# A change to a kernel

A Trainium2 kernel in Tile for eight cores. Each change is traced through the code before it is run; then its result is given, and at the end why.

## The inputs

From the reference program:

~~~python
kernel_name = 'mk_adj_resnorm_d2_adj_512_242202'
~~~

The reference program's inputs, by name, type and shape, before any split over the cores:

~~~text
x: bfloat16 [4096, 512]
adj: bfloat16 [4096, 4096]
L0_gnn_weight: bfloat16 [512, 512]
L0_gnn_linear_i: bfloat16 [1, 8, 64]
L0_gnn_linear_j: bfloat16 [1, 8, 64]
L1_gnn_Wks: bfloat16 [8, 512, 64]
L1_gnn_Wqs: bfloat16 [8, 512, 64]
L1_gnn_Wvs: bfloat16 [8, 512, 64]
L1_gnn_Wo: bfloat16 [8, 64, 512]
~~~

## The kernel

This version passes the check below. Parts that the changes do not touch are left out, as marked.

~~~python
import concourse.bass as bass
from concourse import mybir
from concourse.masks import make_identity
from contextlib import ExitStack
A = mybir.AluOpType
F = mybir.ActivationFunctionType
AX = mybir.AxisListType
ET = mybir.EngineType
bf = mybir.dt.bfloat16
f32 = mybir.dt.float32
SAFE_A = 20.0
SAFE_N = 600.0
TRIP_N = 590.0
BIG = float(2.0 ** 100)
CH0 = 4
BK = 2048
def input_shard_spec():
    s = ("core_a", "core_b", "hbm")
    return {"x": (s, None), "adj": (s, None)}
def kernel(tc, ins, outs):
    nc = tc.nc
    x, adj, out = ins["x"], ins["adj"], outs[0]
    W = ins["L0_gnn_weight"]
# ... lines 24 to 30 left out
    with ctx:
# ... lines 32 to 34 left out
        psm = ctx.enter_context(tc.psum_pool(name="psm", bufs=1))
        def ps0(shape, dt, name):
            return psm.tile(shape, dt, name=name, tag="p0", bufs=8, offset=0)
        def ps(shape, dt, name):
            return psm.tile(shape, dt, name=name, tag="ps", bufs=3, offset=5 * BK)
        def psd(shape, dt, name):
            return psm.tile(shape, dt, name=name, tag="pm", bufs=2, offset=6 * BK)
        def psd3(shape, dt, name):
            return psm.tile(shape, dt, name=name, tag="pm3", bufs=3, offset=5 * BK)
        nc.scalar.preload_act_table_set("natural_log_exp_and_others")
        xs = const.tile([128, 4, 512], bf, name="xs")
        nc.sync.dma_start(out=xs[:], in_=x.rearrange("(t p) f -> p t f", p=128))
        Ws = const.tile([128, 4, 512], bf, name="Ws", tag="Ws")
        nc.scalar.dma_start(out=Ws[:], in_=W.rearrange("(k p) f -> p k f", p=128))
        lrow = const.tile([8, 128], bf, name="lrow")
        nc.scalar.dma_start(out=lrow[0:4, :], in_=li.rearrange("a h o -> (a h o)").rearrange("(c p) -> c p", p=128))
        nc.scalar.dma_start(out=lrow[4:8, :], in_=lj.rearrange("a h o -> (a h o)").rearrange("(c p) -> c p", p=128))
        adg = const.tile([128, 4], bf, name="adg")
# ... lines 53 to 56 left out
        adr = [big.tile([128, 4, 8, 256], bf, name=f"adr{c}", tag="akt", bufs=2) for c in range(2)]
        def load_adj(c):
            for it in range(4):
                nc.sync.dma_start(out=adr[c][:, it], in_=adj[it * 128:(it + 1) * 128, :].rearrange("p (r q) -> p r q", r=8)[:, :, c * 256:(c + 1) * 256])
        load_adj(0)
        ident = const.tile([128, 128], bf, name="ident")
# ... lines 63 to 66 left out
        neye = const.tile([128, 128], bf, name="neye")
        nc.vector.tensor_scalar(out=neye[:], in0=ident[:], scalar1=-1.0, scalar2=1.0, op0=A.mult, op1=A.add)
        bigI = const.tile([128, 128], bf, name="bigI")
        nc.vector.tensor_scalar(out=bigI[:], in0=ident[:], scalar1=BIG, scalar2=None, op0=A.mult)
        sel8 = const.tile([8, 8, 128], bf, name="sel8", tag="sm")
        nc.vector.tensor_copy(sel8[:], ident[0:8, 0:8].unsqueeze(2).to_broadcast([8, 8, 128]))
        sel2f = const.tile([128, 2], bf, name="sel2f")
# ... lines 74 to 76 left out
        ones = const.tile([128, 1], bf, name="ones")
        nc.vector.memset(ones[:], 1.0)
        epst = const.tile([128, 1], f32, name="epst")
        nc.vector.memset(epst[:], 1e-5)
        bias01 = const.tile([128, 1], f32, name="bias01")
        nc.vector.memset(bias01[:], 0.01)
        one1 = const.tile([128, 1], f32, name="one1")
        nc.vector.memset(one1[:], 1.0)
        bd = const.tile([128, 4, 16], bf, name="bd")
        nc.vector.memset(bd[:], 0.0)
        MT = [const.tile([128, 8, 512], bf, name=f"MT{t}") for t in range(4)]
        x1 = const.tile([128, 4, 512], f32, name="x1")
        wk = const.tile([128, 4, 8, 64], bf, name="wk")
        wq = const.tile([128, 4, 8, 64], bf, name="wq")
        wv = const.tile([128, 4, 8, 64], bf, name="wv")
        VPo = [const.tile([128, 528], bf, name=f"VPo{t}", tag="o1", bufs=4) for t in range(4)]
        VPd = [const.tile([128, 8, 65], bf, name=f"VPd{t}", tag="o2", bufs=4) for t in range(4)]
        VF = [const.tile([128, 8, 2, 65], bf, name=f"VF{t}", tag="vf", bufs=4) for t in range(4)]
        cf = [const.tile([128, 8, 8], f32, name=f"cf{t}") for t in range(4)]
        ncf = [const.tile([128, 8, 2], f32, name=f"ncf{t}") for t in range(4)]
        rsum = const.tile([128, 4, 2], f32, name="rsum")
        emp = const.tile([128, 4], f32, name="emp")
        blk = const.tile([128, 128], bf, name="blk")
# ... lines 100 to 102 left out
        flg = const.tile([1, 1], mybir.dt.int32, name="flg")
        bads = const.tile([128, 5], f32, name="bads")
        flo = const.tile([128, 8], bf, name="flo")
        nc.gpsimd.memset(flo[:], 0.0)
        fla = const.tile([128, 8, 8], bf, name="fla")
        vpd = nc.dram_tensor("v0_all", [4, 128, 8, 528], bf)
        mone = const.tile([128, 1], f32, name="mone")
        nc.vector.memset(mone[:], -1.0)
        xsm32 = const.tile([128, 68], f32, name="xsm")
        xsm = xsm32[:].bitcast(bf)
        xsa = const.tile([128, 8, 68], f32, name="xsa")
        xT = wrk.tile([128, 4, 512], bf, name="xT", tag="U")
        wl = const.tile([128, 4, 16], bf, name="wl")
        GB = big.tile([128, 8, 512], bf, name="GB", tag="geo", bufs=1)
        VP = [big.tile([128, 8, 528], bf, name=f"VP{t}", tag="vv", bufs=4) for t in range(4)]
        def rstd_of(mv):
            t = wrk.tile([128, 1], f32, name="lnv")
            nc.scalar.activation(t[:], mv[:, 1:2], F.Ln, bias=epst[:])
            r = wrk.tile([128, 1], f32, name="rstd")
            nc.scalar.activation(r[:], t[:], F.Exp, scale=-0.5)
            return r
        with tc.manual_schedule(engines={ET.PE, ET.DVE, ET.Activation}):
# ... lines 125 to 129 left out
            WT = wrk.tile([128, 4, 512], bf, name="WT", tag="U")
# ... lines 131 to 153 left out
            ee4 = wrk.tile([128, 4, 8], bf, name="ee4")
            cc4 = wrk.tile([128, 4, 8], bf, name="cc4")
            gg4 = wrk.tile([128, 4, 8], bf, name="gg4")
            uub4 = wrk.tile([128, 4, 8], bf, name="uub4")
            gT = wrk.tile([8, 512], bf, name="gT", tag="b1", bufs=4)
            def own_a():
                ap = ps0([128, 64], f32, "aps")
                for t in range(4):
                    for kt in range(4):
                        nc.tensor.matmul(ap[:, t * 16:(t + 1) * 16], xT[:, kt, t * 128:(t + 1) * 128], wl[:, kt, :], start=(kt == 0), stop=(kt == 3))
                ac = wrk.tile([128, 4, 16], f32, name="ac")
                nc.vector.tensor_scalar(out=ac[:].rearrange("p t c -> p (t c)"), in0=ap[:], scalar1=SAFE_A, scalar2=-SAFE_A, op0=A.min, op1=A.max)
                nc.scalar.activation(ee4[:], ac[:, :, 8:16], F.Exp)
                nc.scalar.activation(gg4[:], ac[:, :, 0:8], F.Exp, scale=0.8)
                nc.scalar.activation(cc4[:], ac[:, :, 8:16], F.Exp, scale=-0.8)
                nc.scalar.copy(xsm32[:, 4:68], ap[:])
            def own_mm(t):
                wpt[t] = ps0([128, 512], f32, "wps")
                for kt in range(4):
                    nc.tensor.matmul(wpt[t][:], xT[:, kt, t * 128:(t + 1) * 128], Ws[:, kt, :], start=(kt == 0), stop=(kt == 3))
            def own_val(t):
                v = VPo[t][:, 0:520].rearrange("p (h o) -> p h o", h=8)
                nc.vector.tensor_tensor(out=v[:, :, 0:64], in0=wpt[t][:].rearrange("p (h o) -> p h o", h=8), in1=ee4[:, t, :].unsqueeze(2).to_broadcast([128, 8, 64]), op=A.mult)
                nc.scalar.copy(v[:, :, 64:65], ee4[:, t, :].unsqueeze(2))
                nc.scalar.copy(VPo[t][:, 520:528], cc4[:, t, :])
            def own_u():
                uu = wrk.tile([128, 4, 8], f32, name="uu")
                nc.vector.tensor_tensor(out=uu[:], in0=gg4[:], in1=cc4[:], op=A.max)
                nc.vector.tensor_tensor(out=uub4[:], in0=uu[:], in1=adg[:].unsqueeze(2).to_broadcast([128, 4, 8]), op=A.mult)
            def own_g():
                gps = ps0([8, 512], bf, "gps")
                for t in range(4):
                    nc.tensor.transpose(gps[:, t * 128:(t + 1) * 128], gg4[:, t, :], ident[:])
                nc.vector.tensor_copy(gT[:], gps[:])
            def own_diag(t):
                nc.gpsimd.tensor_tensor(out=VPd[t][:], in0=VPo[t][:, 0:520].rearrange("p (h o) -> p h o", h=8), in1=uub4[:, t, :].unsqueeze(2).to_broadcast([128, 8, 65]), op=A.mult)
            def bcast_g(h, cp):
                gb = ps0([128, 512], f32, "gb")
                nc.tensor.matmul(gb[:], sel8[:, h, :], gT[:], start=True, stop=True)
                cp(GB[:, h, :], gb[:])
            def diag_zero(eng, pid, c):
                for it in range(4):
                    if it // 2 == c:
                        d = adr[c][:, it, bass.ds(pid, 1), (it % 2) * 128:(it % 2) * 128 + 128].squeeze(1)
                        eng.tensor_tensor(out=d, in0=d, in1=neye[:], op=A.mult)
            for it in range(4):
                if it == 0:
                    diag_zero(nc.gpsimd, pidp, 0)
                nc.gpsimd.tensor_scalar(out=adr[0][:, it], in0=adr[0][:, it], scalar1=-1.0, scalar2=1.0, op0=A.add, op1=A.mult)
            va_, sa_ = nc.vector.tensor_copy, nc.scalar.copy
            own_a()
            own_g()
# ... lines 206 to 210 left out
            own_mm(2)
            bcast_g(2, va_)
            bcast_g(3, sa_)
            own_val(2)
            own_mm(3)
            bcast_g(6, va_)
            bcast_g(7, sa_)
            own_val(3)
            bcast_g(4, sa_)
            bcast_g(5, va_)
            own_u()
            xps = ps0([128, 4], f32, "xps")
# ... lines 223 to 237 left out
        accA = [psm.tile([128, 512], f32, name=f"accA{i}", offset=i * BK) for i in range(4)]
        accB = psm.tile([128, 512], f32, name="accB", offset=4 * BK)
# ... lines 240 to 243 left out
        def mask_tiles(t, r0):
            tp = ps([128, 2, 512], bf, "tpm")
            for rr in range(2):
                for i in range(4):
                    nc.tensor.transpose(tp[:, rr, i * 128:(i + 1) * 128], adr[t // 2][:, i, r0 + rr, (t % 2) * 128:(t % 2) * 128 + 128], ident[:])
            nc.scalar.activation(MT[t][:, r0:r0 + 2, :], tp[:], F.Identity, bias=one1[:])
        def coef(t):
            nc.vector.tensor_copy(cf[t][:], VP[t][:, :, 520:528])
            nc.vector.tensor_scalar(out=ncf[t][:], in0=cf[t][:, :, CH0:CH0 + 2], scalar1=-1.0, scalar2=None, op0=A.mult)
        def vfac(t, q):
            vv = VP[t][:, :, CH0 * 65:(CH0 + 2) * 65].rearrange("p r (h o) -> p r h o", h=2)
            nc.gpsimd.tensor_tensor(out=VF[t][:, :, q, :], in0=vv[:, :, q, :], in1=VP[t][:, :, 520 + CH0 + q:521 + CH0 + q].to_broadcast([128, 8, 65]), op=A.mult)
        slots = {}
        hold = {}
        Us = {}
        def weights_c(n):
            t, r = n // 8, n % 8
            Wc = wrk.tile([128, 2, 512], bf, name="Wc", tag="Wc", bufs=3)
            for q, h in enumerate(chs):
                sc = ps([128, 512], f32, "sc")
                nc.tensor.matmul(sc[:], ident[:], GB[:, h, :], start=True, stop=False, skip_group_check=True)
                for i in range(4):
                    nc.tensor.matmul(sc[:, i * 128:(i + 1) * 128], adr[t // 2][:, i, r, (t % 2) * 128:(t % 2) * 128 + 128], bigI[:], start=False, stop=(i == 3), skip_group_check=True)
                nc.scalar.activation(Wc[:, q, :], sc[:], F.Relu, bias=ncf[t][:, r, q:q + 1])
                slots[n, h] = Wc[:, q, :]
        def weights_u(n):
            t, r = n // 8, n % 8
            Up = wrk.tile([128, 2, 512], bf, name="Up", tag="Up")
            for q in range(2):
                nc.vector.tensor_scalar(out=Up[:, q, :], in0=GB[:, ahs[q], :], scalar1=cf[t][:, r, ahs[q]:ahs[q] + 1], scalar2=None, op0=A.max)
            Wp = wrk.tile([128, 2, 512], bf, name="Wp", tag="Wp", bufs=3)
            nc.gpsimd.tensor_tensor(out=Wp[:], in0=Up[:], in1=MT[t][:, r, :].unsqueeze(1).to_broadcast([128, 2, 512]), op=A.mult)
            U = Us[n] = wrk.tile([128, 4, 512], bf, name="U", tag="U")
            for q in range(2, na):
                nc.vector.tensor_scalar(out=U[:, q - 2, :], in0=GB[:, ahs[q], :], scalar1=cf[t][:, r, ahs[q]:ahs[q] + 1], scalar2=None, op0=A.max)
            for q in range(2):
                slots[n, ahs[q]] = Wp[:, q, :]
        def weights_d(n):
            t, r = n // 8, n % 8
            U = Us.pop(n)
            Wd = wrk.tile([128, 4, 512], bf, name="Wd", tag="Wd")
            nc.vector.tensor_tensor(out=Wd[:, 0:na - 2, :], in0=U[:, 0:na - 2, :], in1=MT[t][:, r, :].unsqueeze(1).to_broadcast([128, na - 2, 512]), op=A.mult)
            for q in range(2, na):
                slots[n, ahs[q]] = Wd[:, q - 2, :]
        def av0(n, hs):
            t, r = n // 8, n % 8
            for h in hs:
                for i in range(4):
                    dst = accA[i][:, h * 65:(h + 1) * 65] if h < 7 else accB[:, i * 65:(i + 1) * 65]
                    nc.tensor.matmul(dst, slots[n, h][:, i * 128:(i + 1) * 128], VP[t][:, r, h * 65:(h + 1) * 65], start=(n == 0 and h == 7 and i == 0), stop=False, skip_group_check=True)
        def av0f(n):
            t, r = n // 8, n % 8
            for i in range(4):
                nc.tensor.matmul(accA[i][:, CH0 * 65:(CH0 + nC) * 65], MT[t][:, r, i * 128:(i + 1) * 128], VF[t][:, r, 0:nC, :], start=(n == 0), stop=False, skip_group_check=True)
        def adj1_prep(it):
            v = adr[1][:, it].rearrange("p r q -> p (r q)")
            nc.scalar.activation(v, v, F.Identity, bias=mone[:], accum_out=rsum[:, it, 1:2])
        def adj0_sum(it):
            v = adr[0][:, it].rearrange("p r q -> p (r q)")
            nc.scalar.activation(v, v, F.Identity, accum_out=rsum[:, it, 0:1])
        def load_w1():
            for d, sname in ((wk, Wks), (wq, Wqs), (wv, Wvs)):
                nc.vector.tensor_copy(d[:, :, 0, 0:1].squeeze(2), VP[3][:, 0, 520:524])
                for k in range(4):
                    nc.sync.dma_start(out=d[:, k], in_=sname[:, k * 128:(k + 1) * 128, :].rearrange("h p o -> p h o"))
        def mean_wh():
            xsf = wrk.tile([128, 8], f32, name="xsf")
            nc.vector.tensor_reduce(out=xsf[:], in_=xsa[:].bitcast(bf)[:, :, 0:8].rearrange("p r c -> p c r"), axis=AX.X, op=A.add)
            xsv = wrk.tile([128, 4], f32, name="xsv")
            nc.vector.tensor_tensor(out=xsv[:], in0=xsf[:, 0:4], in1=xsf[:, 4:8], op=A.add)
            xh = wrk.tile([128, 2, 4], bf, name="xh")
            nc.vector.tensor_scalar(out=xh[:, 0, :], in0=xsv[:], scalar1=1.0 / 4096, scalar2=None, op0=A.mult)
            nc.vector.scalar_tensor_tensor(out=xh[:, 1, :], in0=xsv[:], scalar=1.0 / 4096, in1=xh[:, 0, :], op0=A.mult, op1=A.subtract)
            xw = hold["xw"] = wrk.tile([128, 8, 128], bf, name="xw", tag="y", bufs=5)
            nc.vector.tensor_copy(xw[:], xh[:].rearrange("p a b -> p (a b)").unsqueeze(2).to_broadcast([128, 8, 128]))
        def mean_mm(s):
            mps = ps([128, 512], f32, "mps")
            for k in range(4):
                nc.tensor.matmul(mps[:], hold["xw"][:, s * 4 + k, :], Ws[:, k, :], start=(k == 0), stop=(k == 3))
            if s == 0:
                hold["meanB"] = const.tile([128, 512], f32, name="meanB", tag="sm")
                nc.scalar.copy(hold["meanB"][:], mps[:])
            else:
                nc.vector.tensor_tensor(out=hold["meanB"][:], in0=hold["meanB"][:], in1=mps[:], op=A.add)
        def empties():
            nc.vector.tensor_tensor(out=emp[:], in0=rsum[:, :, 0], in1=rsum[:, :, 1], op=A.add)
            nc.vector.tensor_tensor(out=emp[:], in0=emp[:], in1=adg[:], op=A.add)
            nc.vector.tensor_scalar(out=emp[:], in0=emp[:], scalar1=-4096.0, scalar2=None, op0=A.is_equal)
        def add_mean(i):
            me = wrk.tile([128, 512], bf, name="me", tag="b1", bufs=4)
            nc.scalar.activation(me[:], hold['meanB'][:], F.Identity, scale=emp[:, i:i + 1])
            nc.gpsimd.tensor_tensor(out=xs[:, i, :], in0=me[:], in1=xs[:, i, :], op=A.add)
# ... lines 336 to 342 left out
        for n in range(32):
# ... lines 344 to 375 left out
            if n == 23:
                wo = const.tile([128, 4, 512], bf, name="wo", tag="Ws")
# ... lines 378 to 390 left out
        dm2 = psm.tile([128, 512], f32, name="dm2", offset=7 * BK)
        def warm(k):
            for _ in range(k):
                nc.tensor.matmul(dm2[:], ident[:], MT[3][:, 7, :], start=True, stop=True)
        KT = [big.tile([128, 2, 8, 512], bf, name=f"KT{t}", tag="akt", bufs=2) for t in range(2)]
        VV = [big.tile([128, 8, 528], bf, name=f"VV{t}", tag="vv", bufs=4) for t in range(4)]
        KTo = [const.tile([128, 4, 128], bf, name=f"KTo{t}", tag="o1", bufs=4) for t in range(4)]
        QV = [const.tile([128, 1032], bf, name=f"QV{t}", tag="vf", bufs=4) for t in range(4)]
        VVo = [QV[t][:, 0:520] for t in range(4)]
        QT = [QV[t][:, 520:1032].rearrange("p (a b) -> p a b", a=4) for t in range(4)]
        VVd = [const.tile([128, 520], bf, name=f"VVd{t}", tag="o2", bufs=4) for t in range(4)]
        den = wrk.tile([128, 4, 8], f32, name="den")
        rd = wrk.tile([128, 4, 8], f32, name="rd")
        def dens(i):
            nc.vector.tensor_scalar(out=den[:, i, 0:7], in0=accA[i][:, 0:455].rearrange("p (h o) -> p h o", h=7)[:, :, 64:65].squeeze(2), scalar1=1e-30, scalar2=None, op0=A.max)
# ... lines 406 to 411 left out
        KR = wrk.tile([128, 4, 512], bf, name="KR", tag="U")
        QR = wrk.tile([128, 4, 512], bf, name="QR", tag="U")
        warm(13)
        X1T = wrk.tile([128, 4, 4, 128], bf, name="X1T", tag="Wd")
        y1s = [wrk.tile([128, 8, 64], f32, name="y1", tag="y", bufs=5) for i in range(4)]
        mvs = [wrk.tile([128, 2], f32, name=f"mv{i}") for i in range(4)]
        rss = [None] * 4
        x1bs = [None] * 4
        def stage_7(i):
            nc.scalar.activation(y1s[i][:, 7, :], accB[:, i * 65:i * 65 + 64], F.Identity, scale=rd[:, i, 7:8])
        def stage_a(i):
            va = accA[i][:, 0:455].rearrange("p (h o) -> p h o", h=7)
            nc.vector.tensor_tensor(out=y1s[i][:, 0:7, :], in0=va[:, :, 0:64], in1=rd[:, i, 0:7].unsqueeze(2).to_broadcast([128, 7, 64]), op=A.mult)
        def stage_a1(i):
            for h in range(7):
                nc.scalar.activation(y1s[i][:, h, :], accA[i][:, h * 65:h * 65 + 64], F.Identity, scale=rd[:, i, h:h + 1])
        def stage_b(i):
            (nc.gpsimd if i else nc.vector).tensor_tensor(out=x1[:, i, :], in0=y1s[i][:].rearrange("p h o -> p (h o)"), in1=xs[:, i, :], op=A.add)
        def stage_ab():
            va = accA[0][:, 0:455].rearrange("p (h o) -> p h o", h=7)
            y = y1s[0][:].rearrange("p h o -> p (h o)")
            for h0, h1 in ((0, 4), (4, 7)):
                nc.vector.tensor_tensor(out=y1s[0][:, h0:h1, :], in0=va[:, h0:h1, 0:64], in1=rd[:, 0, h0:h1].unsqueeze(2).to_broadcast([128, h1 - h0, 64]), op=A.mult)
            nc.gpsimd.tensor_tensor(out=x1[:, 0, 0:256], in0=y[:, 0:256], in1=xs[:, 0, 0:256], op=A.add)
            nc.vector.tensor_tensor(out=x1[:, 0, 256:512], in0=y[:, 256:512], in1=xs[:, 0, 256:512], op=A.add)
            st = wrk.tile([128, 2, 6], f32, name="st2")
            for c in (1, 0):
                nc.vector.bn_stats(st[:, c, :], x1[:, 0, c * 256:(c + 1) * 256])
            nc.vector.bn_aggr(mvs[0][:], st[:])
        def stage_s(i):
            st = wrk.tile([128, 6], f32, name="st")
            nc.vector.bn_stats(st[:], x1[:, i, :])
            nc.vector.bn_aggr(mvs[i][:], st[:])
        def stage_r(i):
            t = wrk.tile([128, 1], f32, name="lnv")
            nc.scalar.activation(t[:], mvs[i][:, 1:2], F.Ln, bias=epst[:])
            rss[i] = wrk.tile([128, 1], f32, name=f"rs{i}")
            nc.scalar.activation(rss[i][:], t[:], F.Exp, scale=-0.5)
        def stage_x(i):
            x1bs[i] = wrk.tile([128, 512], bf, name="x1b", tag="b1", bufs=4)
            nc.vector.tensor_scalar(out=x1bs[i][:], in0=x1[:, i, :], scalar1=mvs[i][:, 0:1], scalar2=rss[i][:], op0=A.subtract, op1=A.mult)
        def stage_x1(i):
            nc.gpsimd.tensor_scalar(out=x1[:, i, :], in0=x1[:, i, :], scalar1=mvs[i][:, 0:1], scalar2=rss[i][:], op0=A.subtract, op1=A.mult)
        qfs = [None] * 4
        def diag_q(i):
            qfs[i] = wrk.tile([128, 4, 128], bf, name="qf", tag="y", bufs=5)
            nc.gpsimd.tensor_tensor(out=qfs[i][:], in0=QT[i], in1=KTo[i][:], op=A.mult)
        def diag_s(i, sd=None):
            if sd is None:
                sd = psm.tile([128, 8], f32, name="sd", offset=7 * BK)
            else:
                sd = accs[sd][1][:, 16 * (i % 2):16 * (i % 2) + 8]
            for hp in range(4):
                nc.tensor.matmul(sd[:, hp * 2:hp * 2 + 2], qfs[i][:, hp, :], sel2f[:], start=True, stop=True, skip_group_check=True)
            pdd = wrk.tile([128, 8], bf, name="pdd")
            nc.scalar.activation(pdd[:], sd[:, 0:8], F.Exp, scale=0.125, bias=bias01[:])
            nc.gpsimd.tensor_tensor(out=VVd[i][:].rearrange("p (h o) -> p h o", h=8), in0=VVo[i].rearrange("p (h o) -> p h o", h=8), in1=pdd[:].unsqueeze(2).to_broadcast([128, 8, 65]), op=A.mult)
# ... lines 469 to 472 left out
        def scores(b):
            g, t, r = b // 32, (b // 8) % 4, b % 8
            S = Ss[b] = psm.tile([128, 2, 4, 128], f32, name="S", bufs=2, offset=0)
            for hp in range(4):
                for e in range(2):
                    nc.tensor.matmul(S[:, e, hp, :], KT[t // 2][e * 64:(e + 1) * 64, t % 2, r, hp * 128:(hp + 1) * 128], QT[g][e * 64:(e + 1) * 64, hp, :], start=True, stop=True)
        def probs(b):
            g, t, r = b // 32, (b // 8) % 4, b % 8
            P = wrk.tile([128, 8, 128], bf, name="P", tag="Wc", bufs=3)
            Pm = Pms[b] = wrk.tile([128, 8, 128], bf, name="Pm", tag="Wp", bufs=3)
            S = Ss.pop(b)[:].rearrange("p e h i -> p (e h) i")
            n = 4 if b == 127 else 8
            for h in range(0, 8, n):
                nc.scalar.activation(P[:, h:h + n], S[:, h:h + n], F.Exp, scale=0.125)
                nc.vector.tensor_tensor(out=Pm[:, h:h + n], in0=P[:, h:h + n], in1=MT[t][:, r, g * 128:(g + 1) * 128].unsqueeze(1).to_broadcast([128, n, 128]), op=A.mult)
        def av1(b):
            g, t, r = b // 32, (b // 8) % 4, b % 8
            first = b % 32 == 0
            if first:
                accs[g] = (psm.tile([128, 512], f32, name=f"bA{g % 2}", offset=(4 + 2 * (g % 2)) * BK),
                           psm.tile([128, 512], f32, name=f"bB{g % 2}", offset=(5 + 2 * (g % 2)) * BK))
# ... lines 494 to 503 left out
            def part(shape, dt):
                n = 1
                for d in shape:
                    n *= d
                w = n if dt == f32 else (n + 1) // 2
                v = tile[:, pos[0]:pos[0] + w]
                pos[0] += w
                if dt != f32:
                    v = v.bitcast(dt)[:, 0:n]
                return v if len(shape) == 1 else v.rearrange("p (a b) -> p a b", a=shape[0]) if len(shape) == 2 else v.rearrange("p (a b c) -> p a b c", a=shape[0], b=shape[1])
            return part
        def new_sq():
            hold["SQ"] = wrk.tile([128, 4, 512], bf, name="SQ", tag="Wd")
        def part_ns(j, raw):
            sq = hold["sq", j] = hold["SQ"][:, j, :]
            nc.gpsimd.tensor_tensor(out=sq, in0=raw, in1=raw, op=A.mult)
        def part_nm(g, j):
            for hp in range(4):
                c = 64 + j * 8 + hp * 2
                nc.tensor.matmul(accs[g][1][:, c:c + 2], hold["sq", j][:, hp * 128:(hp + 1) * 128], sel2f[:], start=True, stop=True, skip_group_check=True)
        def bad_norm(g, j0, j1, c):
            nm = wrk.tile([128, 1], f32, name="nm")
            nc.vector.tensor_reduce(out=nm[:], in_=accs[g][1][:, 64 + j0 * 8:64 + j1 * 8], axis=AX.X, op=A.max)
            nc.vector.tensor_scalar(out=bads[:, c:c + 1], in0=nm[:], scalar1=TRIP_N, scalar2=None, op0=A.is_gt)
        def bad_a():
            am = wrk.tile([128, 1], f32, name="am")
            nc.vector.tensor_reduce(out=am[:], in_=xsa[:, :, 4:68], axis=AX.XY, op=A.max, apply_absolute_value=True)
            nc.vector.tensor_scalar(out=bads[:, 2:3], in0=am[:], scalar1=SAFE_A, scalar2=None, op0=A.is_gt)
        def check(g):
            bad = hold["bad"] = wrk.tile([128, 1], bf, name="bad")
            nc.vector.tensor_reduce(out=bad[:], in_=bads[:], axis=AX.X, op=A.max)
        def check_sum(g):
            nc.tensor.matmul(accs[g][1][0:1, 40:41], hold["bad"][:], ones[:], start=True, stop=True, skip_group_check=True)
            nc.vector.tensor_copy(flo[0:1, 0:1], accs[g][1][0:1, 40:41])
        def any_flag():
            fm = wrk.tile([1, 1], f32, name="fm")
            nc.vector.tensor_reduce(out=fm[:], in_=fla[0:1, :, 0:1].squeeze(2), axis=AX.X, op=A.max)
            nc.vector.tensor_copy(flg[:], fm[:])
        def exact():
            part = carver(big.tile([128, 4096], f32, name="ex0", tag="akt", bufs=2))
# ... lines 544 to 547 left out
            part = carver(big.tile([128, 4096], f32, name="ex2", tag="akt", bufs=2))
# ... lines 549 to 555 left out
            with tc.For_i(0, 8) as h:
# ... lines 557 to 559 left out
                fbC = psm.tile([128, 512], f32, name="fbC", offset=7 * BK)
                for ph in range(2):
                    if ph == 1:
                        nc.vector.tensor_scalar(out=mx, in0=mx, scalar1=-1.0, scalar2=None, op0=A.mult)
                    for r in range(8):
                        nc.sync.dma_start(out=ad, in_=adj[:, r * 512:(r + 1) * 512].rearrange("(i p) q -> p i q", p=128))
                        ab = psm.tile([128, 512], f32, name="fbA", offset=5 * BK)
# ... lines 567 to 574 left out
                        for i in range(4):
# ... lines 576 to 584 left out
                            fbT = psm.tile([128, 4, 128], bf, name="fbT", offset=6 * BK)
# ... lines 586 to 594 left out
            XT = wrk.tile([128, 4, 4, 128], bf, name="XT", tag="Wd")
            for i in range(4):
                y = wrk.tile([128, 512], f32, name="y", tag="y", bufs=5)
                nc.vector.tensor_tensor(out=y[:], in0=o0[:, i], in1=xr[:, i], op=A.add)
                st = wrk.tile([128, 6], f32, name="st")
                nc.vector.bn_stats(st[:], y[:])
                mv = wrk.tile([128, 2], f32, name="mv")
# ... lines 602 to 604 left out
                xb = wrk.tile([128, 512], bf, name="xb", tag="b1", bufs=4)
                nc.vector.tensor_copy(xb[:], x1[:, i, :])
                tp = psm.tile([128, 4, 128], bf, name="xtp", offset=0)
# ... lines 608 to 610 left out
                for w, dst in ((wk, KTo[i][:].rearrange("p a b -> p (a b)")), (wq, QV[i][:, 520:1032])):
                    kp = psm.tile([128, 4, 128], f32, name="xkp", offset=BK)
# ... lines 613 to 616 left out
                vp = psm.tile([128, 512], f32, name="xvp", offset=2 * BK)
# ... lines 618 to 620 left out
            K2 = [big.tile([128, 2, 8, 512], bf, name=f"K2{t}", tag="akt", bufs=2) for t in range(2)]
# ... lines 622 to 627 left out
            part = carver(big.tile([128, 2048], f32, name="ex1", tag="geo", bufs=1))
# ... lines 629 to 631 left out
            for e in range(2):
                lo, hi = e * 64, e * 64 + 64
                with tc.For_i(0, 4) as hp:
                    for g in range(4):
                        nc.vector.tensor_copy(qh[lo:hi, g], QV[g][lo:hi, bass.ds(hp * 128 + 520, 128)])
                    mx = wrk.tile([128, 4], f32, name="mx")
                    nc.vector.memset(mx[:], -3.0e38)
                    fb = psm.tile([128, 512], f32, name="fbX", offset=7 * BK)
                    tpv = fb[:, 256:512].bitcast(bf).rearrange("p (t i) -> p t i", t=4)
                    nc.vector.memset(num, 0.0)
                    for ph in range(2):
                        if ph == 1:
                            nc.vector.tensor_scalar(out=mx[:], in0=mx[:], scalar1=-1.0, scalar2=None, op0=A.mult)
                        for r in range(8):
                            ad = wrk.tile([128, 4, 512], bf, name="ad1", tag="Wd")
                            nc.sync.dma_start(out=ad[:], in_=adj[:, r * 512:(r + 1) * 512].rearrange("(i p) q -> p i q", p=128))
                            kc = wrk.tile([128, 4, 128], bf, name="kc", tag="b1", bufs=4)
# ... lines 649 to 653 left out
                            for g in range(4):
                                Sx = psm.tile([128, 512], f32, name="Sx", offset=6 * BK)
                                nc.tensor.matmul(Sx[:], qh[lo:hi, g, :], kc[lo:hi], start=True, stop=True)
                                ey = wrk.tile([128, 512], bf, name="ey", tag="Up")
                                nc.vector.memset(ey[:], 0.0)
                                nc.vector.tensor_scalar(out=ey[:, g * 128:(g + 1) * 128], in0=ident[:], scalar1=oh[:, r:r + 1], scalar2=None, op0=A.mult)
                                e1 = wrk.tile([128, 512], f32, name="e1", tag="y", bufs=5)
                                nc.vector.tensor_scalar(out=e1[:], in0=Sx[:], scalar1=0.125, scalar2=None, op0=A.mult)
                                nc.vector.scalar_tensor_tensor(out=e1[:], in0=ey[:], scalar=0.01, in1=e1[:], op0=A.mult, op1=A.add)
                                pn = wrk.tile([128, 512], f32, name="pn", tag="y", bufs=5)
# ... lines 664 to 666 left out
                                if ph == 0:
                                    cm = wrk.tile([128, 1], f32, name="cm")
# ... lines 669 to 671 left out
                                pe = wrk.tile([128, 512], bf, name="pe", tag="b1", bufs=4)
# ... lines 673 to 675 left out
                                pt = wrk.tile([128, 4, 128], bf, name="pt", tag="b1", bufs=4)
# ... lines 677 to 680 left out
                    for g in range(4):
                        dr = wrk.tile([128, 2], f32, name="dr")
                        nc.vector.reciprocal(dr[:, 0:1], num[:, g, 64:65])
                        av = wrk.tile([128, 65], bf, name="av")
                        nc.vector.tensor_scalar(out=av[:], in0=num[:, g, :], scalar1=dr[:, 0:1], scalar2=None, op0=A.mult)
                        nc.vector.tensor_copy(VVd[g][:, bass.ds(hp * 130 + e * 65, 65)], av[:])
            EX = [big.tile([128, 2, 8, 512], bf, name=f"EX{t}", tag="akt", bufs=2) for t in range(2)]
            with tc.collective(replica_groups=groups, shared_outs=[EX[t][:] for t in range(2)], sems=1) as cx:
                inc = 0
                for g in range(4):
                    tp = psm.tile([128, 4, 128], bf, name="xtp", offset=0)
                    at = wrk.tile([128, 8, 64], bf, name="xat", tag="b1", bufs=4)
# ... lines 693 to 695 left out
                    aT = wrk.tile([128, 4, 128], bf, name="aT", tag="b1", bufs=4)
                    nc.vector.tensor_copy(aT[:], tp[:])
                    yp = psm.tile([128, 512], f32, name="xyp", offset=BK)
                    for k in range(4):
                        nc.tensor.matmul(yp[:], aT[:, k, :], wo[:, k, :], start=(k == 0), stop=(k == 3))
                    y = wrk.tile([128, 512], f32, name="y", tag="y", bufs=5)
                    nc.vector.tensor_tensor(out=y[:], in0=yp[:], in1=x1[:, g, :], op=A.add)
                    st = wrk.tile([128, 6], f32, name="st")
                    nc.vector.bn_stats(st[:], y[:])
                    mv = wrk.tile([128, 2], f32, name="mv")
                    nc.vector.bn_aggr(mv[:], st[:])
                    rs = rstd_of(mv)
                    ob = wrk.tile([128, 512], bf, name="ob", tag="b1", bufs=4)
# ... lines 709 to 713 left out
        def fin_rd(g):
            bA, bB = accs[g]
            rd1 = hold["rd1"] = wrk.tile([128, 8], f32, name="rd1")
            nc.vector.reciprocal(rd1[:, 0:7], bA[:, 0:455].rearrange("p (h o) -> p h o", h=7)[:, :, 64:65].squeeze(2))
            nc.vector.reciprocal(rd1[:, 7:8], bB[:, 64:65])
            hold["at"] = wrk.tile([128, 8, 64], bf, name="at", tag="b1", bufs=4)
        def fin_norm(g, h0, h1):
            bA, bB = accs[g]
            va = bA[:, 0:455].rearrange("p (h o) -> p h o", h=7)
            at, rd1 = hold["at"], hold["rd1"]
            if h0 < 7:
                h2 = min(h1, 7)
                nc.vector.tensor_tensor(out=at[:, h0:h2, :], in0=va[:, h0:h2, 0:64], in1=rd1[:, h0:h2].unsqueeze(2).to_broadcast([128, h2 - h0, 64]), op=A.mult)
            if h1 == 8:
                nc.vector.tensor_scalar(out=at[:, 7, :], in0=bB[:, 0:64], scalar1=rd1[:, 7:8], scalar2=None, op0=A.mult)
        def fin_tr(g, k0, k1, a=None):
            tp = accs[g if a is None else a][1][:, 256:512].bitcast(bf).rearrange("p (k i) -> p k i", k=4)
            atf = hold["at"][:].rearrange("p h o -> p (h o)")
            for kt in range(k0, k1):
                nc.tensor.transpose(tp[:, kt, :], atf[:, kt * 128:(kt + 1) * 128], ident[:])
        def fin_tc(g, k0, k1, a=None, cp=nc.vector.tensor_copy):
            tp = accs[g if a is None else a][1][:, 256:512].bitcast(bf).rearrange("p (k i) -> p k i", k=4)
            if k0 == 0:
                hold["atT"] = wrk.tile([128, 4, 128], bf, name="atT", tag="b1", bufs=4)
            cp(hold["atT"][:, k0:k1], tp[:, k0:k1])
        def fin_wo(g, kt, c):
            cs = slice(c * 256, c * 256 + 256)
            nc.tensor.matmul(accs[g][0][:, cs], hold["atT"][:, kt, :], wo[:, kt, cs], start=(kt == 0 and c == 0), stop=(kt == 3), skip_group_check=True)
        def fin_res(g):
            y2 = hold["y2"] = wrk.tile([128, 512], f32, name="y2", tag="y", bufs=5)
            nc.vector.tensor_tensor(out=y2[:], in0=accs[g][0][:], in1=x1[:, g, :], op=A.add)
        def fin_ln(g):
            st = wrk.tile([128, 6], f32, name="st")
            nc.vector.bn_stats(st[:], hold["y2"][:])
            mv = hold["mv"] = wrk.tile([128, 2], f32, name="mv")
            nc.vector.bn_aggr(mv[:], st[:])
        def fin_lnv():
            t = hold["lnv"] = wrk.tile([128, 1], f32, name="lnv")
            nc.scalar.activation(t[:], hold["mv"][:, 1:2], F.Ln, bias=epst[:])
        def fin_rs():
            rs = hold["rs"] = wrk.tile([128, 1], f32, name="rstd")
            nc.scalar.activation(rs[:], hold["lnv"][:], F.Exp, scale=-0.5)
        def fin_out(g, cuts=1):
            mv, y2, rs = hold["mv"], hold["y2"], hold["rs"]
            w = 512 // cuts
            EOt = big.tile([128, cuts, 8, w], bf, name=f"EO{cuts}", tag="geo", bufs=1)
            EO = [EOt[:, c] for c in range(cuts)]
            with tc.collective(replica_groups=groups, shared_outs=[EOt[:]] + ([fla[:]] if g == 2 else []), sems=cuts + (g == 2)) as cc:
# ... lines 762 to 764 left out
                for c in range(cuts):
                    ob = wrk.tile([128, w], bf, name="ob", tag="b1", bufs=4)
# ... lines 767 to 776 left out
        def res_hi():
            hold["xh"] = wrk.tile([128, 2, 512], bf, name="xh", tag="Up")
            nc.gpsimd.tensor_copy(hold["xh"][:, 0], x1[:, 3, :])
        def res_lo():
            nc.gpsimd.tensor_tensor(out=hold["xh"][:, 1], in0=x1[:, 3, :], in1=hold["xh"][:, 0], op=A.subtract)
        def res_mm():
            for c in range(2):
                yps.append(psm.tile([128, 512], f32, name=f"yp{c}", offset=c * BK))
                for k in range(2):
                    nc.tensor.matmul(yps[c][:, 0:256], ident[:], hold["xh"][:, k, c * 256:c * 256 + 256], start=(k == 0), stop=False, skip_group_check=True)
        def at_step(b, f, *a):
            todo.setdefault(b, []).append((f, a))
        def step(b):
            if 0 < b < 127:
                scores(b + 1)
            if b in pre:
                pre[b]()
            probs(b)
            for f, a in todo.get(b, []):
                f(*a)
            if b > 1:
                av1(b - 2)
        for g in range(1, 4):
            b0 = 32 * g
            at_step(b0 + 2, fin_rd, g - 1)
            at_step(b0 + 2, fin_norm, g - 1, 0, 4)
            at_step(b0 + 4, fin_norm, g - 1, 4, 8)
            at_step(b0 + 6, fin_tr, g - 1, 0, 2)
            at_step(b0 + 8, fin_tr, g - 1, 2, 4)
            at_step(b0 + 9, fin_tc, g - 1, 0, 4)
            b1, b2 = (b0 + 18, b0 + 31) if g < 3 else (b0 + 11, b0 + 22)
            for k in range(8):
                at_step(b1 + k, fin_wo, g - 1, k // 2, k % 2)
            at_step(b1 + 8, fin_res, g - 1)
            at_step(b1 + 9, fin_ln, g - 1)
            at_step(b2, fin_lnv)
            at_step(b2 + 1, fin_rs)
            at_step(b2 + 2, fin_out, g - 1)
        with tc.collective(replica_groups=groups, shared_outs=[KT[t][:] for t in range(2)] + [VV[t][:] for t in range(4)], sems=8) as cc:
            incs = [None] * 8
            def bank(k):
                return lambda shape, dt, name: psm.tile(shape, dt, name=f"{name}_{k}", offset=k * BK)
            def stage_t(i, cp, pp):
                tp = hold["tp", i] = pp([128, 4, 128], bf, "tp1")
                for k in range(4):
                    nc.tensor.transpose(tp[:, k, :], x1bs[i][:, k * 128:(k + 1) * 128], ident[:])
                if cp is not None:
                    cp(X1T[:, i], tp[:])
            def stage_t2(i, pa, pb):
                for c, pp, cp in ((0, pa, nc.vector.tensor_copy), (1, pb, nc.scalar.copy)):
                    tp = pp([128, 4, 128], bf, f"tp{c}")
                    for k in (2 * c, 2 * c + 1):
                        nc.tensor.transpose(tp[:, k, :], x1bs[i][:, k * 128:(k + 1) * 128], ident[:])
                    cp(X1T[:, i, 2 * c:2 * c + 2], tp[:, 2 * c:2 * c + 2])
            def copy_t(i, cp):
                cp(X1T[:, i], hold["tp", i][:])
            def send_k(i):
                incs[2 * i] = cc.remote_dma_broadcast_einops(KT[i // 2][:, i % 2], KTo[i][:].rearrange("p a b -> p (a b)"), remote_sem=cc.sems[2 * i], repeat="R p f -> S p R f")
            def send_v(i):
                incs[2 * i + 1] = cc.remote_dma_broadcast_einops(VV[i][:, :, 0:520], VVo[i], remote_sem=cc.sems[2 * i + 1], repeat="R p f -> S p R f")
            def wait_k(i):
                cc.wait_inc(cc.sems[2 * i], incs[2 * i], acquire=[KT[i // 2][:, i % 2]])
            def wait_v(i):
                cc.wait_inc(cc.sems[2 * i + 1], incs[2 * i + 1], acquire=[VV[i][:, :, 0:520]])
            def norms(key, pp, h0=0, h1=4):
                cs = slice(h0 * 128, h1 * 128)
                hold["n", key] = pp([128, 512], f32, "n2")
                nc.tensor.matmul(hold["n", key][:, cs], blk[:], hold[key][:, cs], start=True, stop=True, skip_group_check=True)
            def guard(key, raw, dst, h0=0, h1=4):
                cs = slice(h0 * 128, h1 * 128)
                nc.vector.scalar_tensor_tensor(out=dst[:, cs], in0=hold["n", key][:, cs], scalar=SAFE_N, in1=raw[:, cs], op0=A.is_le, op1=A.mult)
            def square(pq, key, h0=0, h1=4):
                if h0 == 0:
                    hold[key] = wrk.tile([128, 512], bf, name="sq", tag="Up")
                nc.scalar.activation(hold[key][:, h0 * 128:h1 * 128], pq[:, h0:h1].rearrange("p a b -> p (a b)"), F.Square)
            def raw_copy(raw, pq, cp=nc.scalar.copy, h0=0, h1=4):
                cp(raw[:, h0 * 128:h1 * 128], pq[:, h0:h1].rearrange("p a b -> p (a b)"))
            def late(raw, pq, key, h0=0, h1=4):
                cs = slice(h0 * 128, h1 * 128)
                nc.vector.tensor_copy(raw[:, cs], pq[:, h0:h1].rearrange("p a b -> p (a b)"))
                if h0 == 0:
                    hold[key] = wrk.tile([128, 512], bf, name="sq", tag="Up")
                (nc.vector if h0 else nc.gpsimd).tensor_tensor(out=hold[key][:, cs], in0=raw[:, cs], in1=raw[:, cs], op=A.mult)
            def proj(w, i, dst, h0, h1, k0=0, k1=4):
                for hp in range(h0, h1):
                    for k in range(k0, k1):
                        nc.tensor.matmul(dst[:, hp, :], w[:, k, 2 * hp:2 * hp + 2, :], X1T[:, i, k, :], start=(k == 0), stop=(k == 3), skip_group_check=True)
            def piece(w, i, dst, p):
                proj(w, i, dst, p // 2, p // 2 + 1, p % 2 * 2, p % 2 * 2 + 2)
            def kflat(i):
                return KTo[i][:].rearrange("p a b -> p (a b)")
            def mm_k(i, pp, h0=0, h1=4):
                hold["kp", i] = pp([128, 4, 128], f32, "kp")
                proj(wk, i, hold["kp", i], h0, h1)
            def mm_q(i, pp, h0=0, h1=4):
                if h0 == 0:
                    hold["qp", i] = pp([128, 4, 128], f32, "qp")
                proj(wq, i, hold["qp", i], h0, h1)
            def guard_k(i):
                guard(("k", i), KR[:, i], kflat(i))
                send_k(i)
            def guard_q(i):
                guard(("q", i), QR[:, i], QV[i][:, 520:1032])
            def vdst(i):
                return VVo[i].rearrange("p (h o) -> p h o", h=8)[:, :, 0:64]
            def mm_v(i, k0, k1, pp):
                if k0 == 0:
                    hold["vp", i] = pp([128, 512], f32, "vp")
                for k in range(k0, k1):
                    nc.tensor.matmul(hold["vp", i][:], X1T[:, i, k, :], wv[:, k, :, :], start=(k == 0), stop=(k == 3))
            def copy_v(i, cp):
                cp(vdst(i), hold["vp", i][:].rearrange("p (h o) -> p h o", h=8))
                send_v(i)
            def part_k(i, p, pp):
                if p == 0:
                    hold["kp", i] = pp([128, 4, 128], f32, "kp")
                piece(wk, i, hold["kp", i], p)
                if p == 7:
                    late(KR[:, i], hold["kp", i], ("k", i))
            def part_kg(i, pp):
                norms(("k", i), pp)
                guard_k(i)
            def part_v(i, p, n, pp):
                if p == 0:
                    hold["vp", i] = pp([128, 512], f32, "vp")
                w = 512 * 4 // n
                k, c = p * 4 // n, p % (n // 4) * w
                nc.tensor.matmul(hold["vp", i][:, c:c + w], X1T[:, i, k, :], wv[:, k, c // 64:(c + w) // 64, :], start=(p == 0), stop=(k == 3), skip_group_check=True)
                if p == n - 1:
                    copy_v(i, nc.vector.tensor_copy)
            def part_q(i, p, g=None):
                if p == 0:
                    hold["qp", i] = bank(7)([128, 4, 128], f32, "qp")[:] if g is None else accs[g][1][:].rearrange("p (a b) -> p a b", a=4)
                if i == 1 and p == 6:
                    hold["qp", i] = bank(6)([128, 4, 128], f32, "qp")[:]
                piece(wq, i, hold["qp", i], p)
                if i == 1 and p == 5:
                    late(QR[:, i], hold["qp", i], ("q", i), 0, 3)
                if p == 7:
                    late(QR[:, i], hold["qp", i], ("q", i), 3 if i == 1 else 0)
            def part_q1(h0, h1, pp):
                norms(("q", 1), pp, h0, h1)
                guard(("q", 1), QR[:, 1], QV[1][:, 520:1032], h0, h1)
            def part_qg(i, g=None):
                norms(("q", i), bank(7) if g is None else (lambda *a: accs[g][1]))
                guard_q(i)
            def late_nm(g, j, i):
                hold["sq", j] = hold["q", i]
                part_nm(g, j)
            va_, sa_ = nc.vector.tensor_copy, nc.scalar.copy
            stage_7(0)
            stage_ab()
            stage_7(1)
            stage_a1(1)
            stage_b(1)
            dens(2)
            dens(3)
            nc.vector.reciprocal(rd[:, 2:4], den[:, 2:4])
            stage_r(0)
            stage_7(2)
            stage_7(3)
            stage_x(0)
            stage_a(2)
            stage_b(2)
            stage_t2(0, bank(5), bank(0))
            stage_s(1)
            warm(2)
            mm_k(0, bank(6), 0, 2)
            square(hold["kp", 0], ("k", 0), 0, 2)
            raw_copy(KR[:, 0], hold["kp", 0], va_, 0, 2)
            mm_k(0, bank(0), 2, 4)
            square(hold["kp", 0], ("k", 0), 2, 4)
            norms(("k", 0), bank(7), 0, 2)
            guard(("k", 0), KR[:, 0], kflat(0), 0, 2)
            raw_copy(KR[:, 0], hold["kp", 0], va_, 2, 4)
            mm_q(0, bank(2), 0, 2)
            norms(("k", 0), bank(4), 2, 4)
            guard(("k", 0), KR[:, 0], kflat(0), 2, 4)
            send_k(0)
            stage_r(1)
            stage_x(1)
            mm_q(0, bank(2), 2, 4)
            square(hold["qp", 0], ("q", 0))
            stage_s(2)
            raw_copy(QR[:, 0], hold["qp", 0])
            stage_a(3)
            stage_b(3)
            stage_t(1, sa_, bank(5))
            stage_r(2)
            mm_v(0, 0, 2, bank(1))
            norms(("q", 0), bank(7))
            mm_v(0, 2, 4, bank(1))
            copy_v(0, sa_)
            guard_q(0)
            stage_x(2)
            mm_k(1, bank(4))
            square(hold["kp", 1], ("k", 1))
            stage_t(2, va_, bank(5))
            raw_copy(KR[:, 1], hold["kp", 1], va_)
            wait_k(0)
            scores(0)
            norms(("k", 1), bank(7))
            guard_k(1)
            part_v(1, 0, 4, bank(6))
            scores(1)
            at_step(0, part_v, 1, 1, 4, bank(6))
            at_step(1, part_v, 1, 2, 4, bank(6))
            at_step(1, part_v, 1, 3, 4, bank(6))
            at_step(1, stage_s, 3)
            at_step(2, stage_r, 3)
            at_step(3, stage_x, 3)
            at_step(5, stage_t, 3, va_, bank(6))
            at_step(2, wait_v, 0)
            at_step(8, part_kg, 2, bank(7))
            for p in range(8):
                at_step(2 + p // 2, part_k, 2, p, bank(7))
                at_step(6 + p // 2, part_v, 2, p, 8, bank(6))
                at_step(10 + p // 2, part_k, 3, p, bank(7))
                at_step((14, 15, 15, 16, 17, 18, 19, 20)[p], part_v, 3, p, 8, bank(6))
                at_step(21 + p, part_q, 1, p)
                at_step(44 + p, part_q, 2, p, 0)
                at_step(76 + p, part_q, 3, p, 1)
            at_step(16, part_kg, 3, bank(7))
            at_step(6, wait_k, 1)
            at_step(9, wait_v, 1)
            at_step(14, wait_k, 2)
            at_step(17, wait_v, 2)
            at_step(22, wait_k, 3)
            at_step(25, wait_v, 3)
            pre[29] = lambda: part_q1(0, 3, bank(7))
            pre[30] = lambda: part_q1(3, 4, bank(6))
            at_step(55, part_qg, 2, 0)
            at_step(87, part_qg, 3, 1)
            at_step(58, late_nm, 0, 4, 2)
            at_step(91, late_nm, 1, 2, 3)
            for i in range(4):
                at_step((9, 45, 57, 88)[i], diag_q, i)
            at_step(31, diag_s, 0)
            at_step(59, diag_s, 1, 0)
            at_step(62, diag_s, 2, 0)
            at_step(94, diag_s, 3, 1)
            for i in range(4):
                at_step((34, 37, 66, 69)[i], stage_x1, i)
            at_step(15, new_sq)
            for j in range(4):
                at_step(16 + 2 * j, part_ns, j, KR[:, j])
                at_step(34 + j, part_nm, 0, j)
            for j in range(2):
                at_step(42 + 2 * j, part_ns, j, QR[:, j])
                at_step(67 + j, part_nm, 1, j)
            at_step(40, bad_norm, 0, 0, 4, 0)
            at_step(48, bad_a)
            at_step(63, bad_norm, 0, 4, 5, 3)
            at_step(71, bad_norm, 1, 0, 2, 1)
            at_step(93, bad_norm, 1, 2, 3, 4)
            at_step(94, check, 1)
            at_step(100, res_hi)
            at_step(103, res_lo)
            at_step(127, res_mm)
            at_step(96, check_sum, 1)
            at_step(126, any_flag)
            for b in range(25):
                step(b)
        for b in range(25, 128):
            step(b)
        dm3 = psm.tile([128, 512], f32, name="dm3", offset=2 * BK)
        def warm3(k):
            for _ in range(k):
                nc.tensor.matmul(dm3[:], ident[:], MT[3][:, 7, :], start=True, stop=True)
        av1(126)
        av1(127)
        fin_rd(3)
        warm3(2)
        at, rd1 = hold["at"], hold["rd1"]
        va = accs[3][0][:, 0:455].rearrange("p (h o) -> p h o", h=7)
        nc.scalar.activation(at[:, 7, :], accs[3][1][:, 0:64], F.Identity, scale=rd1[:, 7:8])
        fin_norm(3, 0, 4)
        fin_tr(3, 0, 2)
        fin_norm(3, 4, 7)
        fin_tc(3, 0, 2, cp=nc.scalar.copy)
        fin_tr(3, 2, 4, 2)
        warm3(1)
        fin_tc(3, 2, 4, 2)
        st2 = wrk.tile([128, 2, 6], f32, name="st2")
        mv = hold["mv"] = wrk.tile([128, 2], f32, name="mv")
        for c in range(2):
            cs = slice(c * 256, c * 256 + 256)
            for kt in range(4):
                nc.tensor.matmul(yps[c][:, 0:256], hold["atT"][:, kt, :], wo[:, kt, cs], start=False, stop=(kt == 3), skip_group_check=True)
            nc.vector.bn_stats(st2[:, c, :], yps[c][:, 0:256])
        nc.vector.bn_aggr(mv[:], st2[:])
        fin_lnv()
        fin_rs()
        hold["y2"] = [yps[c][:, 0:256] for c in range(2)]
        fin_out(3, 2)
        flag = nc.values_load(flg[0:1, 0:1], min_val=0, max_val=128)
        with tc.If(flag > 0):
            exact()
~~~

## The check

Each version is built for the chip and then run in the instruction-level simulator with its race detector on. The run must end, and the outputs must be finite and agree with the reference within bounds. A version can fail by a data race, a semaphore race, a deadlock, NaN or inf, wrong values, a read of memory that it has not written, or a refusal by the build. The simulator fills memory that was never written with NaN and refuses most reads of bytes that still belong to an earlier tile. Tile gives a tile its slot at its first write; tiles of one tag take their slots in the order in which the code first writes them, while other ready work may be reordered; a deadlock over slots is found when the kernel is built.

## Change 1, to the kernel above

~~~diff
--- before.py
+++ after.py
@@ -982,21 +982,21 @@
             at_step(0, part_v, 1, 1, 4, bank(6))
             at_step(1, part_v, 1, 2, 4, bank(6))
             at_step(1, part_v, 1, 3, 4, bank(6))
-            at_step(1, stage_s, 3)
-            at_step(2, stage_r, 3)
-            at_step(3, stage_x, 3)
-            at_step(5, stage_t, 3, va_, bank(6))
+            at_step(3, stage_s, 3)
+            at_step(5, stage_r, 3)
+            at_step(5, stage_x, 3)
+            at_step(7, stage_t, 3, va_, bank(7))
             at_step(2, wait_v, 0)
-            at_step(8, part_kg, 2, bank(7))
+            at_step(9, part_kg, 2, bank(7))
             for p in range(8):
                 at_step(2 + p // 2, part_k, 2, p, bank(7))
                 at_step(6 + p // 2, part_v, 2, p, 8, bank(6))
-                at_step(10 + p // 2, part_k, 3, p, bank(7))
-                at_step((14, 15, 15, 16, 17, 18, 19, 20)[p], part_v, 3, p, 8, bank(6))
+                at_step(11 + p // 2, part_k, 3, p, bank(7))
+                at_step((15, 15, 16, 16, 18, 18, 19, 20)[p], part_v, 3, p, 8, bank(6))
                 at_step(21 + p, part_q, 1, p)
                 at_step(44 + p, part_q, 2, p, 0)
                 at_step(76 + p, part_q, 3, p, 1)
-            at_step(16, part_kg, 3, bank(7))
+            at_step(17, part_kg, 3, bank(7))
             at_step(6, wait_k, 1)
             at_step(9, wait_v, 1)
             at_step(14, wait_k, 2)
@@ -1014,20 +1014,20 @@
             at_step(31, diag_s, 0)
             at_step(59, diag_s, 1, 0)
             at_step(62, diag_s, 2, 0)
-            at_step(94, diag_s, 3, 1)
+            at_step(92, diag_s, 3, 1)
             for i in range(4):
                 at_step((34, 37, 66, 69)[i], stage_x1, i)
             at_step(15, new_sq)
             for j in range(4):
                 at_step(16 + 2 * j, part_ns, j, KR[:, j])
-                at_step(34 + j, part_nm, 0, j)
+                at_step((38, 39, 39, 40)[j], part_nm, 0, j)
             for j in range(2):
                 at_step(42 + 2 * j, part_ns, j, QR[:, j])
-                at_step(67 + j, part_nm, 1, j)
-            at_step(40, bad_norm, 0, 0, 4, 0)
+                at_step(71 + j, part_nm, 1, j)
+            at_step(42, bad_norm, 0, 0, 4, 0)
             at_step(48, bad_a)
             at_step(63, bad_norm, 0, 4, 5, 3)
-            at_step(71, bad_norm, 1, 0, 2, 1)
+            at_step(74, bad_norm, 1, 0, 2, 1)
             at_step(93, bad_norm, 1, 2, 3, 4)
             at_step(94, check, 1)
             at_step(100, res_hi)
~~~

### Trace

1. Hunks in the diff's order.
 - `stage_s(3)` moves 1→3, `stage_r(3)` 2→5, `stage_x(3)` 3→5: they touch x1[:,3], mvs[3], rss[3], and x1bs[3] (tag b1).
 - `stage_t(3)` moves 5→7 and from bank 6 to bank 7: PSUM tile `tp1_7`, X1T[:,3].
 - `part_kg(2)` moves 8→9: bank 7, KTo[2], sems[4].
 - `part_k(3)` moves from 10..13 to 11..14, bank 7. `part_v(3)` moves to 15,15,16,16,18,18,19,20, bank 6, sems[7]. `part_kg(3)` moves 16→17, bank 7, sems[6].
 - `diag_s(3,1)` moves 94→92: accs[1][1] columns 16:24, VVd[3].
 - `part_nm(0,j)` moves from 34..37 to 38,39,39,40; `part_nm(1,j)` from 67,68 to 71,72. `bad_norm` moves 40→42 and 71→74: accs[g][1] columns 64 and up, bads.

2. Statistics of row tile 3. `stage_b(3)` writes x1[:,3] before the step loop. `stage_s(3)` at 3 writes mvs[3], `stage_r(3)` at 5 reads it and makes rss[3], and `stage_x(3)` at 5 reads both. Could the two calls in step 5 run in the wrong order? `todo.setdefault(b, []).append((f, a))` keeps append order, and `stage_r` is appended on the line before `stage_x`. rss[3] is therefore a tile, not None, when `stage_x` is traced. ScalarE to VectorE is a tracked tile dependency.

3. Tag b1 has 4 slots. The x1b tiles are first written in the order 0, 1, 2 (prologue), then 3 (step 5). The next b1 tile is `at` from `fin_rd(0)` at 34. The ring order is the same as before, and the slot that x1b(3) takes held a tile (`me`) used up by `add_mean`. The `st` and `lnv` tiles meet no other taker until steps 59 and 63. Closed.

4. Bank 7, by step:
 - steps 2..5: `part_k(2,p)`, with p=6,7 at 5; `late` then copies kp out to KR[:,2] at 5.
 - step 7: `stage_t(3)` writes four bf16 transposes and `cp(X1T[:, i], tp[:])` reads them.
 - step 9: `norms(("k",2))` writes n2 and `guard` reads it.
 - steps 11..14: `part_k(3)`, with `late` at 14.
 - step 17: `norms(("k",3))` and guard.
 - step 21 on: `part_q(1)`.
 Does any interval overlap? The last bank 7 read of each precedes the next first write: 5<7, 7<9, 9<11, 14<17, 17<21. The square in `late` runs on GpSimd but reads raw in SBUF, so GpSimd never touches PSUM here.

5. The tile in the new bank is `psm.tile(shape, dt, name=f"{name}_{k}", offset=k * BK)` with [128,4,128] bf16, 1024 bytes, inside one 2 KiB bank. Output dtype bf16 equals the input dtype of the transpose, which the Trainium skill's PSUM page requires of transposes. The runs are even and start at multiples of 256 bytes, so its two-slots-per-word rule places each element correctly. The next non-transpose matmul in that bank is `norms` with start=True, so no stale written-bit matters.

6. Would step 7 in bank 6 have collided with `part_v(2)` (6..9)? It would, and the bank change avoids that. Bank 6 now holds: `part_v(1)` at prologue..1, `part_v(2)` at 6..9, `part_v(3)` at 15..20, `part_q(1)` p≥6 from 27, n2 at 30, accs[1] from 34. All are disjoint.

7. Who writes X1T[:,3] before its first read? The writer is `stage_t` at 7; the first reader is `part_k(3,0)` at 11, then `part_v(3,0)` at 15. Closed.

8. `part_v(3)` by hand, n=8, w=256: p=0 → k=0,c=0,start; p=1 → k=0,c=256, no start; p=2,3 → k=1; p=6,7 → k=3. The list is nondecreasing, and equal steps keep p order. Start at p=0 clears the whole bank, so p=1 overwrites its columns and later pieces add. Nothing else enters bank 6 during 15..20. p=7 at 20 calls `send_v(3)`.

9. Sends and waits. `send_k(2)` at 9, `wait_k(2)` at 14, `scores(16)` in step 15. `send_v(2)` at 9, `wait_v(2)` at 17. `send_k(3)` at 17, `wait_k(3)` at 22, `scores(24)` in step 23. `send_v(3)` at 20, `wait_v(3)` at 25, `av1(24)` in step 26. Each incs entry is filled before its wait reads it. Could moving a send behind a wait make a cross-core cycle? At 9 `part_kg(2)` is appended before `wait_v(1)`, and `send_v(1)` went out at step 1. At 17 `part_kg(3)` precedes `wait_v(2)`. Every wait is on a transfer all eight cores issue earlier, and each has its own semaphore. No cycle.

10. "Up" squares: ("k",2) is written at 5 and read at 9; ("k",3) written at 14, read at 17; ("q",1) begins at 26. The lives are disjoint. KR[:,3] is complete at 14 and `part_ns(3)` reads it at 22.

11. Norm columns for group 0. `part_nm(0,0)` writes from column 64 of bank 5, where `fin_rd(0)` reads `bB[:, 64:65]` at 34; 38 is later. `fin_norm(0,4,8)` reads 0:64 at 36. `fin_tr` writes columns 256:512 at 38 and 40, and `fin_tc` reads them at 41. Does start=True in part_nm hurt the transposes between 38 and 41? By the PSUM page, only bits are cleared, bytes stay, and bf16 transposes never accumulate. The transposes likewise leave columns 64:96 intact.

12. `bad_norm(0,0,4,0)` at 42 reads 64:96, all written by 38,39,39,40, and `part_q(2,0,0)` takes the bank over at 44. `hold["sq",0]` is rebound by `part_ns(0, QR…)` at 42, after the last group-0 use. Closed.

13. Group 1: `fin_rd(1)` at 66, `fin_norm` to 68, `part_nm(1,0..1)` at 71,72 with the squares made at 42 and 44, transposes at 70 and 72, copy at 73, `bad_norm` at 74 on 64:80, `part_q(3,0,1)` at 76. In order. SQ lives four steps longer (72), and no printed Wd tile is requested before `exact()`.

14. `diag_s(3,1)` at 92: `diag_q(3)` made qf at 88, after `part_qg(3,1)` at 87. It writes 16:24. `late_nm(1,2,3)` at 91 wrote 80:88, and `bad_norm` at 93 reads those; start=True leaves the data. VVd[3] is ready sooner. Its reader stands in the partly left out `av1`; `av1` for group 3 starts in step 98, later than either position. `check_sum` at 96 uses column 40, still before accs[3] takes bank 7.

15. bads columns 0, 2, 3, 1, 4 are written at 42, 48, 63, 74, 93; `check` reads at 94. All present.

16. Weighing: no fault was found. The riskiest new access is the `tp1_7` transposes of step 7 in bank 7; it closes by `late` at step 5 before it and `at_step(9, part_kg, 2, bank(7))` after it. The forecast is a pass, with residual doubt only over the left-out lines.

Verdict before the run: it passes the check (chance of passing: 94 in 100).

### Result

The version passed the check.

## Why change 1 passed

A near version deadlocked:

~~~text
concourse.bass_interp.DeadlockException: Deadlock detected!
Tile tp1_6_3183 (needed by I-3184, InstMatmult from kernel.py::822) is waiting for a slot of tag 'offset=12288 bytes=2048 bufs=1 align_bytes=32' of pool 'psm' (bufs=1); all of that tag's slots are held by vp_6_3108.
If the tiles on a line above must be live at the same time, raise bufs= for their tag or give some of them another tag.
If tiles on the same bytes must be live at the same time, give one of them other bytes, for example with offset= or a larger ring window.
Core 0, ins I-3185, InstMatmult from kernel.py::822 deadlocked waiting for instruction I-3184, InstMatmult from kernel.py::822 to start in instruction I-3185
[cut]
~~~

From that version to this one:

~~~diff
--- before.py
+++ after.py
@@ -985,17 +985,17 @@
             at_step(3, stage_s, 3)
             at_step(5, stage_r, 3)
-            at_step(6, stage_x, 3)
-            at_step(9, stage_t, 3, va_, bank(6))
+            at_step(5, stage_x, 3)
+            at_step(7, stage_t, 3, va_, bank(7))
             at_step(2, wait_v, 0)
-            at_step(8, part_kg, 2, bank(7))
+            at_step(9, part_kg, 2, bank(7))
             for p in range(8):
                 at_step(2 + p // 2, part_k, 2, p, bank(7))
                 at_step(6 + p // 2, part_v, 2, p, 8, bank(6))
-                at_step(10 + p // 2, part_k, 3, p, bank(7))
-                at_step((14, 15, 15, 16, 17, 18, 19, 20)[p], part_v, 3, p, 8, bank(6))
+                at_step(11 + p // 2, part_k, 3, p, bank(7))
+                at_step((15, 15, 16, 16, 18, 18, 19, 20)[p], part_v, 3, p, 8, bank(6))
                 at_step(21 + p, part_q, 1, p)
                 at_step(44 + p, part_q, 2, p, 0)
                 at_step(76 + p, part_q, 3, p, 1)
-            at_step(16, part_kg, 3, bank(7))
+            at_step(17, part_kg, 3, bank(7))
             at_step(6, wait_k, 1)
             at_step(9, wait_v, 1)
~~~

The rule comes from the message and the check's account of slots: a tile placed at a fixed PSUM offset with `bufs=1` is alone there, and the next tile on those bytes gets the slot only when the holder's accesses are over. The weakest place is the transposes of row tile 3.

In the near version they stand in `at_step(9, stage_t, 3, va_, bank(6))`. `at_step(6 + p // 2, part_v, 2, p, 8, bank(6))` opens vp at step 6 and issues p=6 and 7 at step 9. The `stage_t` line precedes the loop, so at step 9 `tp1_6` needs its slot before those two pieces and before `copy_v`. Offset 12288 is 6 × 2048, bank 6. The message names exactly this: tp1_6_3183 waits and vp_6_3108 holds. Later vp pieces stand behind the transposes on TensorE, so the slot is never freed.

The passing version has `at_step(7, stage_t, 3, va_, bank(7))`. In bank 7, `part_k(2)` ends at step 5, where `late` reads it out, and `part_kg(2)` opens n2 only at 9. `part_k(3)` follows at 11 to 14 and `part_kg(3)` at 17. Putting `stage_x` at 5 makes `x1bs[3]` before step 7, and X1T[:,3] is ready before its first reader at 11.

On a chip. No chip run of this version is shown, and a pass in the simulator leaves that open.

The trace in hindsight. The forecast was right. Steps 4 and 6 decided it: bank 7's tiles at 2..5, 7, 9, 11..14, 17 and 21 do not overlap, and step 6 saw that bank 6 at step 7 would meet `part_v(2)` of steps 6..9, the same pair of tiles as in the near version's failure at step 9.

The recount confirms norm columns 64:96, the four extra steps of SQ (68 to 72), and `check` at 94 after all five columns of `bads`.

Step 3's claim that x1b(3) takes a slot last held by `me` is an inference, since the calls and their order are left out. Step 14 leans on the partly left out `av1`. The pass shows only that neither led to a fault in the check.

To carry over. When steps that share a fixed PSUM bank are moved in a schedule, list each tile's first write and last read per bank, including the order of calls within one step, and check that no tile opens while an earlier one still has pieces to issue.
